# A change to a kernel

A Trainium2 kernel in raw Bass. Each change is traced through the code before it is run; then its result is given, and at the end why.

## The inputs

From the reference program:

~~~python
kernel_name = 'mk_xattn_ffn_d1_seqx_r2_861f9f'
~~~

The reference program's inputs, by name, type and shape:

~~~text
x: float32 [2, 2048, 512]
ctx_1024: float32 [2, 77, 512]
L0_xattn_Wq: float32 [512, 512]
L0_xattn_bq: float32 [512]
L0_xattn_Wk: float32 [512, 512]
L0_xattn_bk: float32 [512]
L0_xattn_Wv: float32 [512, 512]
L0_xattn_bv: float32 [512]
L0_xattn_Wo: float32 [512, 512]
L0_xattn_bo: float32 [512]
L0_ffn_w_gate: float32 [1408, 512]
L0_ffn_w_up: float32 [1408, 512]
L0_ffn_w_down: float32 [512, 1408]
~~~

## The kernel

This version passes the check below. Parts that the changes do not touch are left out, as marked.

~~~python
from contextlib import ExitStack
import numpy as np
import concourse.bass as bass
from concourse import mybir
F32 = mybir.dt.float32
F32R = mybir.dt.float32r
BF16 = mybir.dt.bfloat16
I16 = mybir.dt.int16
ACT = mybir.ActivationFunctionType
ALU = mybir.AluOpType
AX = mybir.AxisListType
P = 128
B, SEQ, E = 2, 2048, 512
CTX = 77
HEADS, HD = 16, 32
FF = 1408
EC = E // P
FC = FF // P
T = B * SEQ // P
# ... lines 20 to 24 left out
S_HEADS = 6
S_PARTS = [(0, 0, 4), (1, 4, 6), (1, 6, 8), (2, 8, 12), (3, 12, 16)]
HALF_HEADS = HEADS // 2
HALF_ROWS = HALF_HEADS * CTX
PV_CHUNKS = -(-HALF_ROWS // P)
VW = HD + 1
def pv_chunk(k):
    lo, hi = k * P, min((k + 1) * P, HALF_ROWS)
    return hi - lo, lo // CTX, (hi - 1) // CTX
PLACED = sum(pv_chunk(k)[2] - pv_chunk(k)[1] + 1 for k in range(PV_CHUNKS))
# ... lines 35 to 44 left out
GU_N = 352
GU = FF // GU_N
HQ_GROUPS = [(0, 4), (4, 8), (8, FC)]
# ... lines 48 to 50 left out
def reached(value):
    return not isinstance(value, int) or value > 0
def bcast(ap, n):
    return ap.unsqueeze(2).to_broadcast([ap.shape[0], ap.shape[1], n])
# ... lines 55 to 57 left out
    def __init__(self, lo=None, hi=None):
        self.cols = slice(lo, hi)
        self.blocks = slice(lo and lo // BLK, hi and hi // BLK)
ALL = Part()
class Quant:
    def __init__(self, ctx, nc, name, n):
        nb = n // BLK
        sb = lambda s, shape, dt=F32: ctx.enter_context(nc.sbuf_tensor(f"{name}_{s}", shape, dt))
        sem = lambda s: ctx.enter_context(nc.semaphore(f"{name}_{s}"))
# ... lines 67 to 73 left out
    def block_max(self, v, src, part=ALL):
        v.tensor_reduce(self.amax[:, part.blocks], blocks(src[:, part.cols]), AX.X, ALU.max,
                        apply_absolute_value=True).then_inc(self.amax_ready, 1)
    def block_scale(self, v, done, factor=1.0 / QMAX, part=ALL):
# ... lines 78 to 80 left out
    def invert(self, v, done, part=ALL):
        v.wait_ge(self.scale_ready, done)
        v.reciprocal(self.inv[:, part.blocks], self.scale[:, part.blocks]).then_inc(self.inv_ready, 1)
    def negate(self, v, done, factor=1.0, part=ALL):
# ... lines 85 to 87 left out
    def divide(self, v, done, src, part=ALL):
# ... lines 89 to 91 left out
    def shift(self, s, done, part=ALL):
        s.wait_ge(self.z_ready, done)
        s.activation(self.magic[:, part.cols], self.z[:, part.cols], ACT.Copy, scale=ULP_SHIFT).then_inc(self.shifted_ready, 1)
    def make_magic(self, v, done, part=ALL):
# ... lines 96 to 98 left out
    def add_magic(self, v, done, part=ALL):
# ... lines 100 to 102 left out
    def take_magic(self, v, done, part=ALL):
# ... lines 104 to 106 left out
    def rescale(self, v, done, out, part=ALL):
# ... lines 108 to 110 left out
def split_matmuls(pe, out, pairs, rhs_slice=None):
    n = len(pairs)
    last = None
    for i, (lh, ll, rh, rl) in enumerate(pairs):
        pe.matmul(out, lh, rh, start=(i == 0), stop=False)
        pe.matmul(out, lh, rl, start=False, stop=False)
        last = pe.matmul(out, ll, rh, start=False, stop=(i == n - 1))
# ... lines 118 to 121 left out
class Setup:
    def __init__(self, nc):
        with ExitStack() as sctx:
            def row(*tiles):
                sctx.enter_context(nc.sbuf_tensor(f"kept_{tiles[0][0]}", [P, KEPT], F32))
                made = [sctx.enter_context(nc.sbuf_tensor(name, shape, F32)) for name, shape in tiles]
                used = sum(int(np.prod(shape[1:])) for _, shape in tiles)
                sctx.enter_context(nc.sbuf_tensor(f"left_{tiles[0][0]}", [P, ROOM - used], F32))
                return made
# ... lines 131 to 138 stand in the diff
        self.setup = Setup(nc)
        self.wguh, self.wgul = sb("wguh", [P, EC, 2 * FF], F32R), sb("wgul", [P, EC, 2 * FF], F32R)
        self.ident = sb("ident", [P, P])
        self.half_neg, self.eps = sb("half_neg", [P, 1]), sb("eps", [P, 1])
        self.minus_one, self.over_qmax = sb("minus_one", [P, 1]), sb("over_qmax", [P, 1])
        self.xin = sb("xin", [P, RING, E])
# ... lines 145 to 148 left out
        self.xn_ps = ctx.enter_context(nc.psum_tensor("xn_ps", [P, 512], F32))
        self.x1_stored, self.wd_stored = ctx.enter_context(nc.semaphore("x1_stored")), ctx.enter_context(nc.semaphore("wd_stored"))
GU_PIECES = 2 * FC
PIECES = GU_PIECES + FC
class FfnInput:
    def __init__(self, ctx, nc, k):
        sb = lambda name, shape: ctx.enter_context(nc.sbuf_tensor(name, shape, F32))
        sem = lambda name: ctx.enter_context(nc.semaphore(name))
# ... lines 157 to 165 left out
    def x1(self, t):
        return self.k.xin[:, (t + T) % RING, :]
# ... lines 168 to 171 left out
    def norm_stats(self, dve, t):
        dve.wait_ge(self.x1_loaded, 16 * (t + 1))
        dve.bn_stats(self.stats[:], self.x1(t)).then_inc(self.stats_ready, 1)
        dve.wait_ge(self.stats_ready, 1)
        dve.wait_ge(self.stats_ready, t + 1)
        dve.bn_aggr(self.mv[:], self.stats[:]).then_inc(self.mv_ready, 1)
# ... lines 178 to 193 left out
    def block_max(self, dve, t):
        dve.wait_ge(self.xc_ready, t + 1)
        self.quant.block_max(dve, self.k.xn[:])
# ... lines 197 to 207 left out
    def transpose(self, pe, t):
        pe.wait_ge(self.xq_ready, t + 1)
        if reached(t):
            pe.wait_ge(self.xql_ready, t)
        for c in range(EC):
            last = pe.transpose(self.k.xn_ps[:, c * P:(c + 1) * P], self.k.w_q[:, c * P:(c + 1) * P], self.k.ident[:])
        last.then_inc(self.xqT_done, 1)
    def high(self, act, t):
        act.wait_ge(self.xqT_done, t + 1)
        act.activation(self.k.xnh[:].rearrange("p c k -> p (c k)"), self.k.xn_ps[:], ACT.Copy).then_inc(self.xqh_ready, 1)
    def low(self, dve, t):
        dve.wait_ge(self.xqh_ready, t + 1)
        dve.tensor_tensor(self.k.xnl[:].rearrange("p c k -> p (c k)"), self.k.xn_ps[:],
                          self.k.xnh[:].rearrange("p c k -> p (c k)").bitcast(F32), ALU.subtract).then_inc(self.xql_ready, 1)
def attention(nc, k, f, x, ctx_in, Wq, bq, Wk, bk, Wv, bv, Wo, bo, w_gate, w_up, w_down, x1_dram, wd_dram):
    with ExitStack() as ctx:
        sb = lambda name, shape, dt=F32: ctx.enter_context(nc.sbuf_tensor(name, shape, dt))
        ps = lambda name, shape: ctx.enter_context(nc.psum_tensor(name, shape, F32))
        sem = lambda name: ctx.enter_context(nc.semaphore(name))
        TP = 3
        ident = k.ident
        ident16 = sb("ident16", [P, P], BF16)
        mask = sb("mask", [P, CTX], BF16)
# ... lines 231 to 248 stand in the diff
            kp = sps("kp", [P, 2, 512])
            sps("under_s", [P, 512])
            tp = sps("tp", [P, TP, E])
        q = sb("q", [P, E])
# ... lines 253 to 258 left out
        x1 = sb("x1", [P, 2, E])
        woh, wol = sb("woh", [P, EC, E], F32R), sb("wol", [P, EC, E], F32R)
        att = sb("att", [P, E])
        ath, atl = sb("ath", [P, EC, P], F32R), sb("atl", [P, EC, P], F32R)
        wd_out = sb("wd_out", [P, 2, 2, E], F32R)
        q_ps = ps("q_ps", [P, 512])
# ... lines 265 to 277 stand in the diff
        xb_ready = sem("xb_ready")
        xnT_done, xnh_ready, xnl_ready = sem("xnT_done"), sem("xnh_ready"), sem("xnl_ready")
        q_done, q_copied, qT_done, q_ready = sem("q_done"), sem("q_copied"), sem("qT_done"), sem("q_ready")
        s_done, smax_ready, nsmax_ready, probs_ready = (sem(n) for n in ("s_done", "smax_ready", "nsmax_ready", "probs_ready"))
        pT_done, pT_ready = sem("pT_done"), sem("pT_ready")
        pv_done, rsum_ready, att_ready = sem("pv_done"), sem("rsum_ready"), sem("att_ready")
        atT_done, ath_ready, atl_ready = sem("atT_done"), sem("ath_ready"), sem("atl_ready")
        wo_done, x1_ready, x1_stored = sem("wo_done"), sem("x1_ready"), k.x1_stored
        wq_ready, wT_done = sem("wq_ready"), sem("wT_done")
# ... lines 287 to 289 left out
        LAST = T + 1
# ... lines 291 to 305 left out
        def _(sp):
# ... lines 307 to 315 left out
            def load_piece(n):
# ... lines 317 to 320 left out
                if n < GU_PIECES:
                    src = (w_gate, w_up)[n // FC].rearrange("(f p) d -> f p d", p=P)[n % FC]
                    dst = w_in[:, n % 2, :]
                else:
                    c = n - GU_PIECES
                    src = w_down.rearrange("(r p) f -> p r f", p=P)[:, :, c * P:(c + 1) * P]
                    dst = w_in[:, n % 2, :].rearrange("p (r f) -> p r f", f=P)
                sp.dma_start(dst, src).then_inc(piece_loaded, 16)
            def store_piece(n):
# ... lines 330 to 332 left out
                if c >= 1:
                    sp.wait_ge(wd_stored, 16 * c)
# ... lines 335 to 350 stand in the diff
            for t in range(2, RING):
# ... lines 352 to 366 stand in the diff
                store(t)
                if t + RING < T:
                    load(t + RING)
                else:
                    f.load(sp, t + RING - T, x1_t[t + RING - T])
# ... lines 372 to 374 left out
        def _(pool):
            def row_scale(t):
                pool.wait_ge(mv_ready, t + 1)
                if reached(t):
                    pool.wait_ge(rstd_ready, t)
                pool.tensor_tensor(veps[:], mv[:, 1:2], k.eps[:], ALU.add).then_inc(veps_ready, 1)
                pool.wait_ge(veps_ready, t + 1)
                pool.tensor_tensor(rstd[:], veps[:], k.half_neg[:], ALU.pow).then_inc(rstd_ready, 1)
# ... lines 383 to 385 left out
            def divide_piece(n):
                wquant.divide(pool, n + 1, w_in[:, n % 2, :])
            def rescale_piece(n):
                if reached(n):
                    pool.wait_ge(wT_done, n)
                wquant.rescale(pool, n + 1, w_q[:]).then_inc(wq_ready, 1)
# ... lines 392 to 398 left out
            pool.memset(ident[:], 0.0).then_inc(ident_zero, 1)
            pool.memset(mask[:], 0.0).then_inc(ident_zero, 1)
            pool.wait_ge(ident_zero, 2)
            pool.affine_select(out=ident[:], in_=ident[:], compare_op=ALU.not_equal, fill=1.0, base=0,
                               pattern=[[-1, P]], channel_multiplier=1).then_inc(ident_ready, 1)
            pool.affine_select(out=mask[:], in_=mask[:], compare_op=ALU.is_ge, fill=MASKED, base=0,
                               pattern=[[-1, CTX]], channel_multiplier=1).then_inc(const_ready, 1)
            pool.memset(k.half_neg[:], -0.5).then_inc(const_ready, 1)
            pool.memset(k.eps[:], LN_EPS).then_inc(pool_consts, 1)
# ... lines 408 to 430 stand in the diff
                f.scalars(pool, t)
        @block.tensor
        def _(pe):
# ... lines 434 to 442 stand in the diff
                            pe.wait_ge(wtl_ready, lows_of(n - TP + 1))
                    if i == 3 and n % TP < 2:
                        pe.wait_ge(v_ready, n % TP + 1)
                    for c in range(EC):
# ... lines 447 to 474 stand in the diff
                if reached(a):
                    pe.wait_ge(q_ready, a)
# ... lines 477 to 481 left out
            def transpose_q(a):
                pe.wait_ge(q_copied, a + 1)
                for c in range(EC):
                    last = pe.transpose(q_ps[:, c * P:(c + 1) * P], q[:, c * P:(c + 1) * P], ident[:])
                last.then_inc(qT_done, 1)
            def transpose_piece(n):
                pe.wait_ge(wq_ready, n + 1)
                if isinstance(n, int):
                    pe.wait_ge(xnl_ready, (1, 2, 2)[n] if n < 3 else min(n, T))
                    if n == 2:
                        pe.wait_ge(wl_ready, 2)
                else:
                    pe.wait_ge(xnl_ready, n)
                for c in range(4):
                    last = pe.transpose(xn_ps[:, c * P:(c + 1) * P], w_q[:, c * P:(c + 1) * P], ident[:])
                last.then_inc(wT_done, 1)
            def transpose_att(t):
# ... lines 499 to 501 left out
                for c in range(EC):
                    last = pe.transpose(w_ps[:, c * P:(c + 1) * P], att[:, c * P:(c + 1) * P], ident[:])
                last.then_inc(atT_done, 1)
            def transpose_probs(t):
                pe.wait_ge(probs_ready, S_BANKS * (t + 1))
                for i in range(2 * PV_CHUNKS):
                    half, c = divmod(i, PV_CHUNKS)
                    rows = pv_chunk(c)[0]
# ... lines 510 to 513 left out
            def transpose_xn(t):
# ... lines 515 to 519 left out
                for c in range(EC):
                    last = pe.transpose(xn_ps[:, c * P:(c + 1) * P], xn[:, c * P:(c + 1) * P], ident[:])
# ... lines 522 to 527 left out
            def scores(a):
# ... lines 529 to 535 left out
                for i, (c, h0, h1) in enumerate(S_PARTS):
# ... lines 537 to 541 left out
                    last = pe.matmul(out, qt[:, c, :], kbd[:, b, c, (h0 % 4) * CTX:(h0 % 4 + h1 - h0) * CTX],
                                     start=not causal, stop=True)
                    if i in (1, 3, 4):
                        last.then_inc(s_done, 1)
            def probs_v(t):
                pe.wait_ge(pT_ready, S_BANKS * (t + 1))
                if reached(t):
# ... lines 549 to 557 stand in the diff
                        i = half * PV_CHUNKS + c
                        last = pe.matmul(o_ps[:, half, h0 * VW:(h1 + 1) * VW], probsT[0:rows, i, :],
                                         vbd[0:rows, b, half, c, 0:(h1 - h0 + 1) * VW],
                                         start=(c == 0), stop=(c == PV_CHUNKS - 1), skip_group_check=True)
                    last.then_inc(pv_done, 1)
# ... lines 563 to 568 stand in the diff
                    transpose_probs(a - 1)
                if valid(a):
# ... lines 571 to 587 left out
            weight_transposed(1)
            transpose_xn(0)
# ... lines 590 to 604 stand in the diff
            def att_high(t):
                act.wait_ge(atT_done, t + 1)
                if reached(t):
                    act.wait_ge(wo_done, t)
                act.activation(ath[:].rearrange("p c k -> p (c k)"), w_ps[:], ACT.Copy).then_inc(ath_ready, 1)
# ... lines 610 to 614 left out
            def piece_high(n, down):
                act.wait_ge(wT_done, n + 1)
                if down:
                    c = n - GU_PIECES
                    if isinstance(c, int) and c >= 2:
                        act.wait_ge(wd_stored, 16 * (c - 1))
                    if not isinstance(c, int):
                        act.wait_ge(wd_stored, 16 * (c - 1))
                    dst = wd_out[:, c % 2, 0, :].rearrange("p (c k) -> p c k", k=P)
                else:
                    dst = k.wguh[:, :, bass.ds(n * P, P)]
                act.activation(dst, xn_ps[:].rearrange("p (c k) -> p c k", k=P), ACT.Copy).then_inc(wh_ready, 1)
# ... lines 627 to 639 left out
            def exps(t):
                if reached(t):
                    act.wait_ge(pT_done, S_BANKS * t)
                for bank in range(S_BANKS):
                    act.wait_ge(nsmax_ready, S_BANKS * t + bank + 1)
                    heads = range(bank * S_HEADS, min((bank + 1) * S_HEADS, HEADS))
                    for h in heads:
                        o = (h % S_HEADS) * CTX
                        last = act.activation(probs[:, h * CTX:(h + 1) * CTX], s_ps[:, bank, o:o + CTX], ACT.Exp,
                                              bias=nsmax[:, h:h + 1], scale=SCALE)
                    last.then_inc(probs_ready, 1)
            def iteration(a, n, down=None):
                down = n >= GU_PIECES if isinstance(n, int) else down
# ... lines 653 to 671 left out
                if piece(n):
                    piece_high(n, down)
                if first_input(a, 0):
                    act.wait_ge(q_done, T)
                    f.high(act, 0)
            def weight_high(i):
# ... lines 678 to 712 stand in the diff
        @block.vector
        def _(dve):
            def att_low(t):
# ... lines 716 to 718 left out
                dve.tensor_tensor(atl[:].rearrange("p c k -> p (c k)"), w_ps[:],
                                  ath[:].rearrange("p c k -> p (c k)").bitcast(F32), ALU.subtract).then_inc(atl_ready, 1)
            def q_bias(t):
                dve.wait_ge(qT_done, t + 1)
                if reached(t):
                    dve.wait_ge(s_done, S_BANKS * t)
                dve.tensor_tensor(qt[:], q_ps[:].rearrange("p (c k) -> p c k", k=P), bcast(bqc[:], P), ALU.add).then_inc(q_ready, 1)
# ... lines 726 to 735 left out
            def score_max(t):
                if reached(t):
                    dve.wait_ge(probs_ready, S_BANKS * t)
                for bank in range(S_BANKS):
                    h0, h1 = bank * S_HEADS, min((bank + 1) * S_HEADS, HEADS)
                    dve.wait_ge(s_done, S_BANKS * t + bank + 1)
                    dve.tensor_reduce(smax[:, h0:h1],
                                      s_ps[:, bank, 0:(h1 - h0) * CTX].rearrange("p (h s) -> p h s", s=CTX),
                                      AX.X, ALU.max).then_inc(smax_ready, 1)
                    dve.wait_ge(smax_ready, S_BANKS * t + bank + 1)
                    dve.tensor_scalar(nsmax[:, h0:h1], smax[:, h0:h1], -SCALE, None, ALU.mult).then_inc(nsmax_ready, 1)
# ... lines 747 to 757 left out
            def norm_stats(t):
                dve.wait_ge(x_loaded, 16 * (t + 1))
                dve.bn_stats(stats[:], xin[:, t % RING, :]).then_inc(stats_ready, 1)
                dve.wait_ge(stats_ready, 1)
                dve.wait_ge(stats_ready, t + 1)
                dve.bn_aggr(mv[:], stats[:]).then_inc(mv_ready, 1)
            def norm_apply(t):
                dve.wait_ge(rstd_ready, t + 1)
                if reached(t):
                    dve.wait_ge(xnT_done, t)
                dve.tensor_scalar(xn[:], xin[:, t % RING, :], mv[:, 0:1], rstd[:, 0:1],
                                  ALU.subtract, ALU.mult).then_inc(xn_ready, 1)
            def piece_low(n, down):
                dve.wait_ge(wh_ready, n + 1)
                if down:
                    c = n - GU_PIECES
                    high, low = (wd_out[:, c % 2, i, :].rearrange("p (c k) -> p c k", k=P) for i in range(2))
                else:
                    high, low = (w[:, :, bass.ds(n * P, P)] for w in (k.wguh, k.wgul))
                dve.tensor_tensor(low, xn_ps[:].rearrange("p (c k) -> p c k", k=P), high.bitcast(F32),
                                  ALU.subtract).then_inc(wl_ready, 1)
            def iteration(a, n, down=None):
# ... lines 780 to 826 left out
                if piece(n):
                    piece_low(n, down)
                if first_input(a, 0):
                    f.low(dve, 0)
            def biases():
                dve.wait_ge(small_done, 1)
# ... lines 833 to 838 stand in the diff
                    dve.wait_ge(wth_ready, n + 1)
                    dve.tensor_tensor(lo[:, n % EC, :], tp[:, n % TP, :], hi[:, n % EC, :].bitcast(F32),
                                      ALU.subtract).then_inc(wtl_ready, 1)
            def piece_scales(n):
                dve.wait_ge(piece_loaded, 16 * (n + 1))
                wquant.block_max(dve, w_in[:, n % 2, :])
                if reached(n):
                    dve.wait_ge(wq_ready, n)
                wquant.block_scale(dve, n + 1)
                wquant.invert(dve, n + 1)
                wquant.negate(dve, n + 1)
            def piece_rounded(n):
                wquant.make_magic(dve, n + 1)
                wquant.add_magic(dve, n + 1)
                wquant.take_magic(dve, n + 1)
            dve.wait_ge(ident_ready, 1)
# ... lines 855 to 878 stand in the diff
def feed_forward(nc, k, f, x1_dram, wd_dram, st_dram, out):
    with ExitStack() as ctx:
        sb = lambda name, shape, dt=F32: ctx.enter_context(nc.sbuf_tensor(name, shape, dt))
        sem = lambda name: ctx.enter_context(nc.semaphore(name))
        ident = k.ident
        wd = sb("wd", [P, 2, FC, E], F32R)
        silu = sb("silu", [P, 2, GU_N])
        hid = sb("hid", [P, FF])
        hqf = sb("hqf", [P, FC, P])
        hqh, hql = sb("hqh", [P, FC, P], F32R), sb("hql", [P, FC, P], F32R)
        y = sb("y", [P, 2, E])
        hquant = Quant(ctx, nc, "hquant", FF)
# ... lines 891 to 895 left out
        ps = lambda name, shape: ctx.enter_context(nc.psum_tensor(name, shape, F32))
        g_ps = ps("g_ps", [P, 2, 512])
        u_ps = ps("u_ps", [P, 2, 512])
        hq_ps = ps("hq_ps", [P, 2, 4, P])
        d_ps = ps("d_ps", [P, E])
        wd_loaded = sem("wd_loaded")
        xqh, xql, xquant = k.xnh, k.xnl, k.quant
        gate_done, up_done, silu_ready, hid_ready = (sem(n) for n in ("gate_done", "up_done", "silu_ready", "hid_ready"))
        cols_ready, rows_done, rows_ready = sem("cols_ready"), sem("rows_done"), sem("rows_ready")
        rows_stored, wide_loaded, hgt_loaded = sem("rows_stored"), sem("wide_loaded"), sem("hgt_loaded")
        hqf_ready, hqh_ready, hql_ready = sem("hqf_ready"), sem("hqh_ready"), sem("hql_ready")
        last_ready, lastT_done, lasth_ready, lastl_ready = (sem(n) for n in (
            "last_ready", "lastT_done", "lasth_ready", "lastl_ready"))
        down_done, y_ready, y_stored = sem("down_done"), sem("y_ready"), sem("y_stored")
        x1_t = x1_dram.rearrange("(t p) d -> t p d", p=P)
        out_t = out.rearrange("b (t p) d -> (b t) p d", p=P)
        NG = len(HQ_GROUPS)
        END = T - 1
        lasth, lastl = (w[:, 0, 0:FF].rearrange("p (c k) -> p c k", k=P) for w in (k.wguh, k.wgul))
        FIRST_PART, LAST_PART = Part(None, 2 * GU_N), Part(2 * GU_N, None)
        def looped(t):
# ... lines 917 to 930 stand in the diff
        def _(sp):
            def store(t):
                sp.wait_ge(y_ready, t + 1)
# ... lines 934 to 970 left out
        def _(pe):
# ... lines 972 to 988 left out
            def scales_transposed(t):
# ... lines 990 to 992 left out
                pe.transpose(hq_ps[0:FB, 0, 0, :], scale_cols[:], ident[:]).then_inc(rows_done, 1)
            def last_transposed(g):
                pe.wait_ge(last_ready, 1 if g == 0 else 2)
                if g < 2:
                    pe.wait_ge(rows_ready, END)
                else:
                    pe.wait_ge(lastl_ready, g - 1)
                c0, c1 = HQ_GROUPS[g]
# ... lines 1001 to 1024 stand in the diff
                    up(a, 0)
                if looped(a - 1):
# ... lines 1027 to 1031 left out
                    up(a, 2)
                    gate(a, 3)
                if valid(a + 1):
# ... lines 1035 to 1048 stand in the diff
                act.wait_ge(gate_done, GU * t + c + 1)
                if reached(GU * t + c - 1):
                    act.wait_ge(hid_ready, GU * t + c - 1)
                act.activation(silu[:, c % 2, :], g_ps[:, c % 2, 0:GU_N], ACT.Silu).then_inc(silu_ready, 1)
            def turn_scales(t):
                act.wait_ge(hquant.scale_ready, t + 1)
                if reached(t):
                    act.wait_ge(rows_done, t)
                act.activation(scale_cols[:].rearrange("p (b c) -> p b c", c=FC),
                               hquant.scale[:].rearrange("p (c b) -> p b c", c=FC), ACT.Copy).then_inc(cols_ready, 1)
            def scale_rows_out(t):
                act.wait_ge(rows_done, t + 1)
                if reached(t):
                    act.wait_ge(rows_stored, 16 * t)
# ... lines 1063 to 1071 stand in the diff
                act.activation(lasth[:, c0:c1, :], hq_ps[:, g % 2, 0:c1 - c0, :], ACT.Copy).then_inc(lasth_ready, 1)
            def iteration(a):
                if valid(a + 1) and reached(a):
                    f.centre(act, a + 1)
# ... lines 1076 to 1083 stand in the diff
                    hq_high(a - 2)
                if valid(a):
                    silu_of_gate(a, 0)
# ... lines 1087 to 1091 left out
                if is_end(a):
                    hquant.shift(act, T, FIRST_PART)
                if valid(a):
                    silu_of_gate(a, 3)
# ... lines 1096 to 1105 stand in the diff
                dve.wait_ge(silu_ready, GU * t + c + 1)
                dve.wait_ge(up_done, GU * t + c + 1)
                dve.tensor_tensor(hid[:, c * GU_N:(c + 1) * GU_N], u_ps[:, c % 2, 0:GU_N], silu[:, c % 2, :],
                                  ALU.mult).then_inc(hid_ready, 1)
            def grid(t):
                dve.wait_ge(hquant.sum_ready, t + 1)
                if reached(t):
                    dve.wait_ge(hgt_loaded, 16 * t)
                dve.scalar_tensor_tensor(out=hg[:], in0=hquant.magic[:], scalar=ULP_FLOOR, in1=hquant.z[:],
                                         op0=ALU.max, op1=ALU.subtract).then_inc(hquant.grid_ready, 1)
            def hq_full(t):
                dve.wait_ge(hgt_loaded, 16 * (t + 1))
                dve.wait_ge(wide_loaded, 16 * (P // BLK) * (t + 1))
# ... lines 1119 to 1132 stand in the diff
                hquant.divide(dve, done, hid[:], part)
            def round_last(part, done):
                hquant.make_magic(dve, done, part)
                hquant.add_magic(dve, done, part)
                hquant.take_magic(dve, done, part)
                hquant.rescale(dve, done, hquant.z[:], part).then_inc(last_ready, 1)
            def add_residual(t):
# ... lines 1140 to 1146 stand in the diff
                if h:
                    hquant.block_max(dve, hid[:])
                if x:
                    f.norm_stats(dve, a + 1)
                if h:
                    if reached(a - 1):
                        dve.wait_ge(cols_ready, a - 1)
                    hquant.block_scale(dve, done)
# ... lines 1155 to 1162 stand in the diff
                    add_residual(a - 3)
                if x:
                    f.block_max(dve, a + 1)
# ... lines 1166 to 1183 left out
                if looped(a - 2):
                    hq_low(a - 2)
                if valid(a):
                    gate_times_up(a, 2)
# ... lines 1188 to 1206 stand in the diff
    st_dram = nc.dram_tensor("st_dram", (P // BLK, FC * P), F32, kind="Internal").ap()
    with ExitStack() as ctx:
        k = Shared(ctx, nc)
        f = FfnInput(ctx, nc, k)
        attention(nc, k, f, x, ctx_in, Wq, bq, Wk, bk, Wv, bv, Wo, bo, w_gate, w_up, w_down, x1_dram, wd_dram)
# ... lines 1212 to 1228 left out
~~~

## The check

Each version is built for the chip and then run in the instruction-level simulator with its race detector on. The run must end, and the outputs must be finite and agree with the reference within bounds. A version can fail by a data race, a semaphore race, a deadlock, NaN or inf, wrong values, a read of memory that it has not written, or a refusal by the build. The simulator fills memory that was never written with NaN and refuses most reads of bytes that still belong to an earlier tile.

## Change 1, to the kernel above

~~~diff
--- before.py
+++ after.py
@@ -131,8 +131,7 @@
             self.w_nat = [row((f"w_nat{i}", [P, EC, E]))[0] for i in range(4)]
             self.wkt, self.wvt = row(("wkt", [P, EC, E]))[0], row(("wvt", [P, EC, E]))[0]
             self.cin, self.ctxT = row(("cin", [CTX, B, E]), ("ctxT", [P, EC, B, CTX]))
-            self.bk_row, self.bv_row, self.bias_nat, self.ones = row(
-                ("bk_row", [1, E]), ("bv_row", [1, E]), ("bias_nat", [EC, P]), ("ones", [1, B * CTX]))
+            self.bv_all, self.bias_nat = row(("bv_all", [CTX, E]), ("bias_nat", [EC, 2, P]))
 class Shared:
     def __init__(self, ctx, nc):
         sb = lambda name, shape, dt=F32: ctx.enter_context(nc.sbuf_tensor(name, shape, dt))
@@ -231,18 +230,19 @@
         vext = sb("vext", [CTX, B, 2, HALF_HEADS, VW])
         wqh, wql = sb("wqh", [P, EC, E], F32R), sb("wql", [P, EC, E], F32R)
         bqc = sb("bqc", [P, EC])
+        bkc = sb("bkc", [P, EC])
         bo_all = sb("bo_all", [P, E])
         kbd = sb("kbd", [P, B, EC, 4 * CTX])
         vbd = sb("vbd", [P, B, 2, PV_CHUNKS, PV_HEADS * VW])
         xin, xn, xnh, xnl, w_q, wquant, xn_ps = k.xin, k.xn, k.xnh, k.xnl, k.w_q, k.quant, k.xn_ps
         w_in = sb("w_in", [P, 2, E])
-        x_loaded, piece_loaded, v_placed = sem("x_loaded"), sem("piece_loaded"), sem("v_placed")
+        x_loaded, piece_loaded, v_placed = sem("x_loaded"), sem("piece_loaded"), [sem(f"v_placed{b}") for b in range(B)]
         stats = sb("stats", [P, 6])
         mv = sb("mv", [P, 2])
         veps = sb("veps", [P, 1])
         rstd = sb("rstd", [P, 1])
         w_nat, wkt, wvt, cin, ctxT = k.setup.w_nat, k.setup.wkt, k.setup.wvt, k.setup.cin, k.setup.ctxT
-        bk_row, bv_row, bias_nat, ones = k.setup.bk_row, k.setup.bv_row, k.setup.bias_nat, k.setup.ones
+        bv_all, bias_nat = k.setup.bv_all, k.setup.bias_nat
         with ExitStack() as sctx:
             sps = lambda name, shape, dt=F32: sctx.enter_context(nc.psum_tensor(name, shape, dt))
             sps("under_q", [P, 512])
@@ -265,13 +265,13 @@
         s_ps = ps("s_ps", [P, S_BANKS, 512])
         o_ps = ps("o_ps", [P, 2, 512])
         w_ps = ps("w_ps", [P, 512])
-        w_loaded, in_loaded, bias_loaded = [sem(f"w_loaded{i}") for i in range(4)], sem("in_loaded"), sem("bias_loaded")
+        w_loaded, in_loaded = [sem(f"w_loaded{i}") for i in range(5)], sem("in_loaded")
         ident_zero, ident_ready, const_ready = sem("ident_zero"), sem("ident_ready"), sem("const_ready")
         wt_done, wth_ready, wtl_ready = sem("wt_done"), sem("wth_ready"), sem("wtl_ready")
         small_done, small_ready = sem("small_done"), sem("small_ready")
         k_done, kbd_ready = sem("k_done"), sem("kbd_ready")
         v_done, v_ready = sem("v_done"), sem("v_ready")
-        rows_loaded = sem("rows_loaded")
+        rows_loaded, bv_loaded = sem("rows_loaded"), sem("bv_loaded")
         zeroed, pool_consts = sem("zeroed"), sem("pool_consts")
         stats_ready, mv_ready, veps_ready, rstd_ready, xn_ready = (sem(n) for n in (
             "stats_ready", "mv_ready", "veps_ready", "rstd_ready", "xn_ready"))
@@ -335,16 +335,18 @@
                 sp.dma_start(wd_dram[:, :, c, :], wd_out[:, c % 2].bitcast(F32)).then_inc(wd_stored, 16)
             def load_weight(i, w):
                 sp.dma_start(w_nat[i][:], w.rearrange("(c p) d -> p c d", p=P)).then_inc(w_loaded[i], 16)
-            load_weight(0, Wk)
+            for d, loaded in ((0, w_loaded[0]), (E // 2, w_loaded[4])):
+                sp.dma_start(w_nat[0][:, :, d:d + E // 2],
+                             Wk.rearrange("(c p) d -> p c d", p=P)[:, :, d:d + E // 2]).then_inc(loaded, 16)
             sp.dma_start(cin[:], ctx_in.rearrange("b s d -> s b d")).then_inc(in_loaded, 16)
-            sp.dma_start(bias_nat[:], bq.rearrange("(c p) -> c p", p=P)).then_inc(in_loaded, 16)
-            for dst, row in ((bk_row, bk), (bv_row, bv)):
-                sp.dma_start(dst[:], row.rearrange("(a n) -> a n", a=1)).then_inc(bias_loaded, 16)
+            for i, row in enumerate((bq, bk)):
+                sp.dma_start(bias_nat[:, i, :], row.rearrange("(c p) -> c p", p=P)).then_inc(in_loaded, 16)
             load(0)
             load_weight(1, Wq)
             load_piece(0)
             load(1)
             load_weight(2, Wv)
+            sp.dma_start(bv_all[:], bv.rearrange("(a n) -> a n", a=1).to_broadcast(bv_all.shape)).then_inc(bv_loaded, 16)
             sp.dma_start(bo_all[:], bo.rearrange("(a n) -> a n", a=1).to_broadcast(bo_all.shape)).then_inc(rows_loaded, 16)
             load_piece(1)
             load_weight(3, Wo)
@@ -352,15 +354,16 @@
                 load(t)
             load_piece(2)
             load_piece(3)
-            sp.wait_ge(v_ready, B)
             sp.wait_ge(const_ready, 3)
             sp.wait_ge(zeroed, 2)
-            for c in range(PV_CHUNKS):
-                rows, h0, h1 = pv_chunk(c)
-                for h in range(h0, h1 + 1):
-                    lo, hi = max(h * CTX, c * P), min((h + 1) * CTX, c * P + rows)
-                    sp.dma_start(vbd[lo - c * P:hi - c * P, :, :, c, (h - h0) * VW:(h - h0 + 1) * VW],
-                                 vext[lo - h * CTX:hi - h * CTX, :, :, h, :]).then_inc(v_placed, 16)
+            for b in range(B):
+                sp.wait_ge(v_ready, b + 1)
+                for c in range(PV_CHUNKS):
+                    rows, h0, h1 = pv_chunk(c)
+                    for h in range(h0, h1 + 1):
+                        lo, hi = max(h * CTX, c * P), min((h + 1) * CTX, c * P + rows)
+                        sp.dma_start(vbd[lo - c * P:hi - c * P, b, :, c, (h - h0) * VW:(h - h0 + 1) * VW],
+                                     vext[lo - h * CTX:hi - h * CTX, b, :, h, :]).then_inc(v_placed[b], 16)
             for t in range(T):
                 if t + 4 < PIECES:
                     load_piece(t + 4)
@@ -408,23 +411,22 @@
             pool.memset(k.minus_one[:], -1.0).then_inc(pool_consts, 1)
             pool.memset(k.over_qmax[:], 1.0 / QMAX).then_inc(pool_consts, 1)
             pool.memset(vext[:, :, :, :, HD:VW], 1.0).then_inc(const_ready, 1)
-            pool.memset(ones[:], 1.0).then_inc(const_ready, 1)
             pool.memset(kbd[:], 0.0).then_inc(zeroed, 1)
             pool.memset(vbd[:], 0.0).then_inc(zeroed, 1)
-            pool.wait_ge(const_ready, 4)
+            pool.wait_ge(const_ready, 3)
             pool.wait_ge(pool_consts, 3)
             row_scale(0)
+            row_scale(1)
             divide_piece(0)
-            row_scale(1)
             rescale_piece(0)
+            divide_piece(1)
             pool.wait_ge(rows_loaded, 16)
             add_bias(0)
+            rescale_piece(1)
+            row_scale(2)
+            divide_piece(2)
             add_bias(1)
-            divide_piece(1)
-            row_scale(2)
-            rescale_piece(1)
             add_bias(2)
-            divide_piece(2)
             rescale_piece(2)
             run(pool, iteration, 1)
             for t in range(2):
@@ -434,9 +436,9 @@
             def lows_of(n):
                 return max(0, min(n - EC, EC)) + max(0, n - 3 * EC)
             def weight_transposed(i):
-                pe.wait_ge(w_loaded[i], 16)
                 for d in range(EC):
                     n = i * EC + d
+                    pe.wait_ge(w_loaded[4 if i == 0 and d >= EC // 2 else i], 16)
                     if n >= TP:
                         pe.wait_ge(wth_ready, n - TP + 1)
                         if reached(lows_of(n - TP + 1)):
@@ -447,28 +449,28 @@
                         last = pe.transpose(tp[:, n % TP, c * P:(c + 1) * P], w_nat[i][:, c, d * P:(d + 1) * P], ident[:])
                     last.then_inc(wt_done, 1)
             def biases():
-                pe.wait_ge(in_loaded, 16 * 2)
+                pe.wait_ge(in_loaded, 16 * 3)
                 for b in range(B):
                     for c in range(EC):
                         pe.transpose(kp[:, b, c * P:c * P + CTX], cin[:, b, c * P:(c + 1) * P], ident[0:CTX, 0:CTX])
-                pe.transpose(s_ps[:, 2, 0:EC], bias_nat[:], ident[0:EC, 0:EC]).then_inc(small_done, 1)
+                for i in range(2):
+                    last = pe.transpose(s_ps[:, 2, 8 * i:8 * i + EC], bias_nat[:, i, :], ident[0:EC, 0:EC])
+                last.then_inc(small_done, 1)
             def keys():
-                pe.wait_ge(small_ready, 2)
+                pe.wait_ge(small_ready, 3)
                 pe.wait_ge(wth_ready, EC)
-                pe.wait_ge(bias_loaded, 16 * 2)
-                pe.wait_ge(const_ready, 4)
                 for c in range(EC):
                     out = kp[:, c // 2, (c % 2) * 256:(c % 2) * 256 + B * CTX]
                     for d in range(EC):
-                        pe.matmul(out, wkt[:, d, c * P:(c + 1) * P], ctxT[:, d, :, :].rearrange("p b s -> p (b s)"),
-                                  start=(d == 0), stop=False)
-                    last = pe.matmul(out, bk_row[0:1, c * P:(c + 1) * P], ones[0:1, :], start=False, stop=True)
+                        last = pe.matmul(out, wkt[:, d, c * P:(c + 1) * P],
+                                         ctxT[:, d, :, :].rearrange("p b s -> p (b s)"),
+                                         start=(d == 0), stop=(d == EC - 1))
                 last.then_inc(k_done, 1)
             def values(b):
                 pe.wait_ge(wth_ready, 3 * EC)
                 for d in range(EC):
-                    pe.matmul(o_ps[0:CTX, b, :], ctxT[:, d, b, :], wvt[:, d, :], start=(d == 0), stop=False)
-                pe.matmul(o_ps[0:CTX, b, :], ones[0:1, 0:CTX], bv_row[0:1, :], start=False, stop=True).then_inc(v_done, 1)
+                    last = pe.matmul(o_ps[0:CTX, b, :], ctxT[:, d, b, :], wvt[:, d, :], start=(d == 0), stop=(d == EC - 1))
+                last.then_inc(v_done, 1)
             def project_q(a):
                 pe.wait_ge(xnh_ready, a + 1)
                 pe.wait_ge(xnl_ready, a + 1)
@@ -549,9 +551,11 @@
                     pe.wait_ge(att_ready, 2 * t)
                 b = t // TB
                 if not reached(t):
-                    pe.wait_ge(v_placed, 16 * PLACED)
+                    pe.wait_ge(v_placed[0], 16 * PLACED)
                     pe.wait_ge(wth_ready, 4 * EC)
                     pe.wait_ge(wtl_ready, 2 * EC)
+                elif isinstance(t, int) and t == 1:
+                    pe.wait_ge(v_placed[1], 16 * PLACED)
                 for half in range(2):
                     for c in range(PV_CHUNKS):
                         rows, h0, h1 = pv_chunk(c)
@@ -563,6 +567,8 @@
             def iteration(a, n, down=None):
                 if valid(a):
                     project_q(a)
+                if isinstance(a, int) and a == 1:
+                    transpose_piece(2)
                 if valid(a - 2):
                     transpose_att(a - 2)
                 if valid(a - 1):
@@ -590,15 +596,14 @@
             keys()
             project_q(0)
             weight_transposed(2)
-            transpose_piece(0)
             transpose_q(0)
             values(0)
+            transpose_piece(0)
+            scores(0)
             transpose_xn(1)
-            scores(0)
             values(1)
+            transpose_piece(1)
             weight_transposed(3)
-            transpose_piece(1)
-            transpose_piece(2)
             run(pe, iteration, 1)
         @block.scalar
         def _(act):
@@ -678,35 +683,18 @@
                 for n in range(i * EC, (i + 1) * EC):
                     act.wait_ge(wt_done, n + 1)
                     act.activation((wkt, wqh, wvt, woh)[i][:, n % EC, :], tp[:, n % TP, :], ACT.Copy).then_inc(wth_ready, 1)
-            def keys():
-                act.wait_ge(k_done, 1)
-                act.wait_ge(zeroed, 1)
-                for b in range(B):
-                    for i in range(4):
-                        r = slice(i * HD, (i + 1) * HD)
-                        last = act.activation(
-                            kbd[r, b, :, i * CTX:(i + 1) * CTX],
-                            kp[r].rearrange("p a (c s) -> p (a c) s", c=2)[:, :, b * CTX:(b + 1) * CTX], ACT.Copy)
-                last.then_inc(kbd_ready, 1)
-            def values(b):
-                act.wait_ge(v_done, b + 1)
-                act.activation(vext[:, b, :, :, 0:HD].rearrange("s a h d -> s (a h) d"),
-                               o_ps[0:CTX, b, :].rearrange("s (h d) -> s h d", d=HD), ACT.Copy).then_inc(v_ready, 1)
             weight_high(0)
             weight_high(1)
             xn_high(0)
             wquant.shift(act, 1)
-            keys()
             q_copy(0)
             weight_high(2)
             piece_high(0, False)
-            values(0)
+            wquant.shift(act, 2)
             xn_high(1)
-            wquant.shift(act, 2)
             exps(0)
-            values(1)
+            piece_high(1, False)
             weight_high(3)
-            piece_high(1, False)
             wquant.shift(act, 3)
             piece_high(2, False)
             run(act, iteration, 1)
@@ -833,6 +821,26 @@
                 dve.tensor_copy(ctxT[:].rearrange("p c b s -> p b c s"),
                                 kp[:].rearrange("p b (c s) -> p b c s", s=P)[:, :, :, 0:CTX]).then_inc(small_ready, 1)
                 dve.tensor_copy(bqc[:], s_ps[:, 2, 0:EC]).then_inc(small_ready, 1)
+                dve.tensor_copy(bkc[:], s_ps[:, 2, 8:8 + EC]).then_inc(small_ready, 1)
+            def keys():
+                dve.wait_ge(k_done, 1)
+                dve.wait_ge(zeroed, 1)
+                dve.wait_ge(small_ready, 3)
+                for b in range(B):
+                    for i in range(4):
+                        r = slice(i * HD, (i + 1) * HD)
+                        last = dve.tensor_tensor(
+                            kbd[r, b, :, i * CTX:(i + 1) * CTX],
+                            kp[r].rearrange("p a (c s) -> p (a c) s", c=2)[:, :, b * CTX:(b + 1) * CTX],
+                            bcast(bkc[r, :], CTX), ALU.add)
+                last.then_inc(kbd_ready, 1)
+            def values(b):
+                if b == 0:
+                    dve.wait_ge(bv_loaded, 16)
+                dve.wait_ge(v_done, b + 1)
+                dve.tensor_tensor(vext[:, b, :, :, 0:HD].rearrange("s a h d -> s (a h) d"),
+                                  o_ps[0:CTX, b, :].rearrange("s (h d) -> s h d", d=HD),
+                                  bv_all[:].rearrange("s (h d) -> s h d", d=HD), ALU.add).then_inc(v_ready, 1)
             def weight_low(i):
                 hi, lo = ((wqh, wql), (woh, wol))[i // 2]
                 for n in range(i * EC, (i + 1) * EC):
@@ -855,24 +863,27 @@
             dve.tensor_copy(ident16[:], ident[:])
             norm_stats(0)
             biases()
-            piece_scales(0)
             norm_apply(0)
-            norm_stats(1)
             weight_low(1)
             xn_low(0)
+            norm_stats(1)
+            piece_scales(0)
+            keys()
+            norm_apply(1)
             piece_rounded(0)
-            norm_apply(1)
+            q_bias(0)
             piece_scales(1)
-            q_bias(0)
+            values(0)
             piece_low(0, False)
+            piece_rounded(1)
+            score_max(0)
             xn_low(1)
-            piece_rounded(1)
             norm_stats(2)
-            score_max(0)
+            piece_scales(2)
+            values(1)
             norm_apply(2)
+            piece_low(1, False)
             weight_low(3)
-            piece_scales(2)
-            piece_low(1, False)
             piece_rounded(2)
             piece_low(2, False)
             run(dve, iteration, 1)
@@ -917,14 +928,23 @@
             return not isinstance(t, int) or 0 <= t < END
         def is_end(t):
             return isinstance(t, int) and t == END
-        LAST = T + 2
+        def is_pen(t):
+            return isinstance(t, int) and t == END - 1
         LOOP_FROM, LOOP_TO = 4, T - 1
+        MID = HQ_GROUPS[1][1]
+        penh, penl = (w[:, 1, 0:FF].rearrange("p (c k) -> p c k", k=P) for w in (k.wguh, k.wgul))
+        def high_of(t):
+            return lasth if is_end(t) else penh if is_pen(t) else hqh[:]
+        def low_of(t):
+            return lastl if is_end(t) else penl if is_pen(t) else hql[:]
+        def sum_of(t):
+            return u_ps[:, 1, :] if is_end(t) else u_ps[:, 0, :] if is_pen(t) else d_ps[:]
         def run(eng, iteration):
             for a in range(LOOP_FROM):
                 iteration(a)
             with eng.Fori(LOOP_FROM, LOOP_TO) as a:
                 iteration(a)
-            for a in range(LOOP_TO, LAST + 1):
+            for a in range(LOOP_TO, T):
                 iteration(a)
         block = ctx.enter_context(nc.Block())
         @block.sync
@@ -1001,24 +1021,28 @@
                 for c in range(c0, c1):
                     transposed = pe.transpose(hq_ps[:, g % 2, c - c0, :], hquant.z[:, c * P:(c + 1) * P], ident[:])
                 transposed.then_inc(lastT_done, 1)
-            def down(t):
-                if reached(t):
-                    pe.wait_ge(y_ready, t)
-                else:
-                    pe.wait_ge(wd_loaded, 16)
-                high, low = (lasth, lastl) if is_end(t) else (hqh, hql)
-                for g, (c0, c1) in enumerate(HQ_GROUPS):
-                    if is_end(t):
-                        pe.wait_ge(lasth_ready, g + 1)
-                        pe.wait_ge(lastl_ready, g + 1)
-                    elif g == 0:
+            def down(t, c0=0, c1=FC):
+                if c0 == 0:
+                    if is_pen(t) or is_end(t):
+                        pe.wait_ge(hid_ready, GU * T)
+                    elif reached(t):
+                        pe.wait_ge(y_ready, t)
+                    else:
+                        pe.wait_ge(wd_loaded, 16)
+                    if not is_end(t):
                         pe.wait_ge(hqh_ready, t + 1)
                         pe.wait_ge(hql_ready, t + 1)
-                    for c in range(c0, c1):
-                        pe.matmul(d_ps[:], high[:, c, :], wd[:, 0, c, :], start=(c == 0), stop=False)
-                        pe.matmul(d_ps[:], high[:, c, :], wd[:, 1, c, :], start=False, stop=False)
-                        summed = pe.matmul(d_ps[:], low[:, c, :], wd[:, 0, c, :], start=False, stop=(c == FC - 1))
-                summed.then_inc(down_done, 1)
+                high, low, total = high_of(t), low_of(t), sum_of(t)
+                for g, (first, end) in enumerate(HQ_GROUPS):
+                    for c in range(max(first, c0), min(end, c1)):
+                        if is_end(t) and c == first:
+                            pe.wait_ge(lasth_ready, g + 1)
+                            pe.wait_ge(lastl_ready, g + 1)
+                        pe.matmul(total, high[:, c, :], wd[:, 0, c, :], start=(c == 0), stop=False)
+                        pe.matmul(total, high[:, c, :], wd[:, 1, c, :], start=False, stop=False)
+                        summed = pe.matmul(total, low[:, c, :], wd[:, 0, c, :], start=False, stop=(c == FC - 1))
+                if c1 == FC:
+                    summed.then_inc(down_done, 1)
             def iteration(a):
                 if valid(a):
                     gate(a, 0)
@@ -1035,14 +1059,15 @@
                     f.transpose(pe, a + 1)
                 if valid(a):
                     up(a, 3)
-                if is_end(a - 1):
-                    last_transposed(0)
-                    last_transposed(1)
                 if valid(a - 2):
                     down(a - 2)
-                if is_end(a - 1):
-                    last_transposed(2)
             run(pe, iteration)
+            last_transposed(0)
+            down(END - 1, 0, MID)
+            last_transposed(1)
+            last_transposed(2)
+            down(END - 1, MID, FC)
+            down(END)
         @block.scalar
         def _(act):
             def silu_of_gate(t, c):
@@ -1063,9 +1088,11 @@
                 act.activation(scale_rows[:], hq_ps[0:FB, 0, 0, :], ACT.Copy).then_inc(rows_ready, 1)
             def hq_high(t):
                 act.wait_ge(hqf_ready, t + 1)
-                if reached(t):
+                if is_pen(t):
+                    act.wait_ge(up_done, GU * T)
+                elif reached(t):
                     act.wait_ge(down_done, t)
-                act.activation(hqh[:], hqf[:], ACT.Copy).then_inc(hqh_ready, 1)
+                act.activation(high_of(t), hqf[:], ACT.Copy).then_inc(hqh_ready, 1)
             def last_high(g):
                 act.wait_ge(lastT_done, g + 1)
                 c0, c1 = HQ_GROUPS[g]
@@ -1076,8 +1103,6 @@
                 if looped(a - 1):
                     turn_scales(a - 1)
                     hquant.shift(act, a)
-                if is_end(a - 1):
-                    hquant.shift(act, T + 1, LAST_PART)
                 if valid(a + 1) and reached(a):
                     xquant.shift(act, PIECES + a + 2)
                 if looped(a - 2):
@@ -1096,10 +1121,12 @@
                 if valid(a + 1):
                     act.wait_ge(up_done, GU * (a + 1))
                     f.high(act, a + 1)
-                if is_end(a - 1):
-                    for g in range(NG):
-                        last_high(g)
             run(act, iteration)
+            hq_high(END - 1)
+            last_high(0)
+            hquant.shift(act, T + 1, LAST_PART)
+            last_high(1)
+            last_high(2)
         @block.vector
         def _(dve):
             def gate_times_up(t, c):
@@ -1119,14 +1146,13 @@
                 dve.tensor_tensor(hqf[:], hgt[:], scale_wide[:], ALU.mult).then_inc(hqf_ready, 1)
             def hq_low(t):
                 dve.wait_ge(hqh_ready, t + 1)
-                dve.tensor_tensor(hql[:], hqf[:], hqh[:].bitcast(F32), ALU.subtract).then_inc(hql_ready, 1)
+                dve.tensor_tensor(low_of(t), hqf[:], high_of(t).bitcast(F32), ALU.subtract).then_inc(hql_ready, 1)
             def last_low(g):
                 dve.wait_ge(lasth_ready, g + 1)
                 c0, c1 = HQ_GROUPS[g]
                 dve.tensor_tensor(lastl[:, c0:c1, :], hq_ps[:, g % 2, 0:c1 - c0, :], lasth[:, c0:c1, :].bitcast(F32),
                                   ALU.subtract).then_inc(lastl_ready, 1)
-            def quantise_last(part, done):
-                hquant.block_max(dve, hid[:], part)
+            def divide_last(part, done):
                 hquant.block_scale(dve, done, part=part)
                 hquant.invert(dve, done, part=part)
                 hquant.negate(dve, done, part=part)
@@ -1140,7 +1166,7 @@
                 dve.wait_ge(down_done, t + 1)
                 if reached(t - 1):
                     dve.wait_ge(y_stored, 16 * (t - 1))
-                dve.tensor_tensor(y[:, t % 2, :], d_ps[:], f.x1(t), ALU.add).then_inc(y_ready, 1)
+                dve.tensor_tensor(y[:, t % 2, :], sum_of(t), f.x1(t), ALU.add).then_inc(y_ready, 1)
             def iteration(a):
                 h, x = looped(a - 1), valid(a + 1) and reached(a)
                 done = a
@@ -1155,8 +1181,6 @@
                     hquant.invert(dve, done)
                     hquant.negate(dve, done)
                     hquant.divide(dve, done, hid[:])
-                if is_end(a - 1):
-                    quantise_last(LAST_PART, T + 1)
                 if looped(a - 2):
                     hq_full(a - 2)
                 if valid(a - 3):
@@ -1188,19 +1212,27 @@
                 if is_end(a):
                     dve.wait_ge(hid_ready, GU * a + 2)
                     dve.wait_ge(cols_ready, END)
-                    quantise_last(FIRST_PART, T)
+                    hquant.block_max(dve, hid[:], FIRST_PART)
+                    divide_last(FIRST_PART, T)
                     round_last(FIRST_PART, T)
+                    hq_full(END - 1)
                 if valid(a):
                     gate_times_up(a, 3)
                 if valid(a + 1):
                     f.low(dve, a + 1)
-                if is_end(a - 1):
-                    round_last(LAST_PART, T + 1)
-                    for g in range(NG):
-                        last_low(g)
                 if valid(a):
                     dve.wait_ge(hid_ready, GU * (a + 1))
             run(dve, iteration)
+            hquant.block_max(dve, hid[:], LAST_PART)
+            hq_low(END - 1)
+            divide_last(LAST_PART, T + 1)
+            last_low(0)
+            round_last(LAST_PART, T + 1)
+            add_residual(T - 3)
+            last_low(1)
+            last_low(2)
+            add_residual(T - 2)
+            add_residual(T - 1)
 def program(nc, x, ctx_in, Wq, bq, Wk, bk, Wv, bv, Wo, bo, w_gate, w_up, w_down, out):
     x1_dram = nc.dram_tensor("x1_dram", (B * SEQ, E), F32, kind="Internal").ap()
     wd_dram = nc.dram_tensor("wd_dram", (P, 2, FC, E), F32, kind="Internal").ap()
~~~

### Trace

1. Inventory, in diff order.
- Setup row 8: `bv_all` [77,512] and `bias_nat` [4,2,128] replace the one-row biases and `ones`.
- Attention: `bkc` is added, `v_placed` becomes a list of B, `w_loaded` has 5 entries, `bv_loaded` replaces `bias_loaded`.
- SP: Wk in two halves, two bias rows, `bv_all` broadcast, `vbd` placement split by b.
- Pool: `ones` gone, `const_ready` 4→3, reordered.
- PE: K and V biases leave the matmuls, reordered, `transpose_piece(2)` moves into iteration 1.
- ACT loses `keys`/`values`; DVE gains them; both reordered.
- FFN: run ends at a=31; tile 30 (pen) uses wguh/wgul chunk 1 and u_ps bank 0, tile 31 uses u_ps bank 1; the tail is written out.

2. Setup space and loads. The row uses 512+256=768 words against 512+512+128+154=1306 before, so `left_` grows. `in_loaded` gets cin, bq, bk: 48, and PE waits `16 * 3`. Wk: d=0,1 read columns 0..255 (`w_loaded[0]`), d=2,3 read 256..511 (`w_loaded[4]`). Each half has its own semaphore, so no partial count can mislead.

3. Small biases. PE transposes bq to s_ps bank 2 columns 0..3 and bk to 8..11; `small_done` follows the last. DVE makes three `small_ready` increments; PE `keys` waits 3, so kp and the bias bank have been read before they are rewritten.

4. DVE `keys`: in0 is PSUM kp[r] as [32,4,77], in1 is `bcast(bkc[r, :], CTX)` [32,4,77], output kbd [32,4,77]; one PSUM input, all starting at partition 32i. It waits `k_done`, `zeroed` 1 and `small_ready` 3, the last covering the same-engine read of bkc and, later, bqc. `values`: one PSUM and one SBUF input, [77,16,32], after `bv_loaded` 16. Legal.

5. Removed waits. PE lost `const_ready` 4, which covered `ones` but also `mask`, used by causal scores. Is mask still ordered? Pool waits `const_ready, 3` (mask, half_neg, vext are exactly three), then `row_scale(0)` raises `rstd_ready`, DVE `norm_apply(0)` waits it and raises xn_ready, which feeds the transpose of xn. DVE `keys` also follows zeroed. The mask is therefore behind a chain of semaphores before scores(0).

6. PSUM aliasing. xn_ps is bank 0, under_q/q_ps 1, kp 2-3, under_s 4, tp 5-7; then s_ps 2-4, o_ps 5-6, w_ps 7. `values(b)` writes o_ps bank b over tp slot b: it waits `wth_ready` 12, and n=10 in weight_transposed(2) already waited lows_of(8)=4. weight_transposed(3): n=12 waits v_ready 1, n=13 waits 2. The increments now come from DVE after its reads, so the old guard still fits.

7. First trips, deadlock hunt. Pool `row_scale(1)` now stands before `divide_piece(0)`: it needs mv_ready 2 from DVE norm_stats(1), which needs only xn_low(0). No piece work lies before that. DVE then runs piece_scales(0), keys, norm_apply(1) (rstd_ready 2), piece_rounded(0) (ACT shift 1 sits before q_copy). q_bias(0) needs q_copy, then PE weight_transposed(2) with ACT weight_high(2): both advance. piece_scales(1) needs wq_ready 1 from Pool, whose magic input is ready.

8. Continuing: transpose_piece(0) → ACT piece_high(0) → shift(2), fed by Pool divide_piece(1) → DVE piece_rounded(1) → score_max(0), whose scores(0) precedes transpose_xn(1) on PE. Then xn_low(1), norm_stats(2), piece_scales(2) (wq_ready 2 from rescale_piece(1)), values(1), norm_apply(2) (Pool row_scale(2) follows rescale_piece(1)), piece_low(1). ACT does exps(0), then piece_high(1), then weight_high(3), matching PE. No cycle appears.

9. `transpose_piece(2)` after project_q(1): it waits wq_ready 3, xnl_ready 2, wl_ready 2. wq_ready 3 needs piece_rounded(2), behind weight_low(3) on DVE and shift(3) behind weight_high(3). Thus tp is drained before later PE work. ACT waits wT_done 3 in piece_high(2); project_q(1) needs only q_ready 1 and x1's highs and lows among its printed waits.

10. Does piece 1 overwrite w_nat[3]? piece_high(1) writes wguh columns 128..255 and now precedes weight_transposed(3). The setup rows begin after KEPT words; w_nat's 2048 words bound KEPT by 768. KEPT's value is in a left-out line; at 256 or more this is safe, at 128 it would be a race. The printed lines prove only that piece 0 fitted. This stays open, not a finding.

11. `v_placed`: PLACED transfers for each b, 16·PLACED each. SP waits v_ready b+1 and const_ready 3, zeroed 2. PE waits list entry 0 at t=0 and entry 1 at t=1; b becomes 1 only at t=16. The total count is waited on for each list entry.

12. FFN iteration 31: looped(30) quantises tile 30 with done=31; down(29) and add_residual(28) run. FIRST_PART waits hid_ready 126 and cols_ready 31. Then `hq_full(END - 1)` waits SP's loads of tile 30. Could SP be behind store(29)? The old DVE order had hq_full(30) before add_residual(29), so a passing SP order must serve tile 30's loads first. ACT's earlier read of hqf is closed by hq_low(29), which waited hqh_ready 30; hq_low(29)'s own read is closed by DVE's wait for amax_ready 32 in divide_last, raised by a block_max issued after it.

13. Pen buffers. ACT `hq_high(30)` writes wguh[:,1,0:1408] after `up_done, GU * T` = 128. The last up follows gate(31,3) on PE, and the skill's TensorE page says matmuls complete in program order; gate reads are over. penl follows hqh_ready 31. u_ps: down(30) waits hid_ready 128, so DVE has read both banks.

14. Tail order. PE: last_transposed(0) (last_ready 1, rows_ready 31), down(30, 0..8) (hqh, hql 31), last_transposed(1) (last_ready 2), (2) (lastl_ready 1), down(30, 8..11), down(31). ACT: hq_high(30), last_high(0), shift(33), last_high(1), (2). DVE: block_max LAST, hq_low(30), divide_last, last_low(0), round_last, add_residual(29), last_low(1), (2), residuals 30, 31. Each wait is met by something earlier. The transposes between the halves write hq_ps banks, so the sum in u_ps bank 0 keeps its bits.

15. Counts: down_done 30, 31, 32 come from down(29), (30, final half), (31). DVE reads u_ps bank 0 while down(31) writes bank 1. amax_ready 33 comes from the moved block_max. LAST is removed; SP and Pool bodies are left out, so whether they lean on `run` past 31 is not visible.

16. Weighing. No printed line fails. The riskiest new access is the pen write over wguh chunk 1, closed by `act.wait_ge(up_done, GU * T)`; KEPT and the unseen SP loop remain as residual risk, a race being the likeliest form. The forecast is a pass.

Verdict before the run: it passes the check (chance of passing: 77 in 100).

### Result

The version passed the check. It also gave the right result on a Trainium2 chip.

## Why change 1 passed

A near version failed with a semaphore race:

~~~text
SemaphoreRace: PE (I-917) waits for semaphore $125 v_placed >= 192, which can be met by SP (I-83) (incremented it to 16), SP (I-84) (incremented it to 32), SP (I-85) (incremented it to 48), SP (I-86) (incremented it to 64), SP (I-87) (incremented it to 80), SP (I-88) (incremented it to 96), SP (I-89) (incremented it to 112), SP (I-90) (incremented it to 128), SP (I-91) (incremented it to 144), SP (I-92) (incremented it to 160), SP (I-93) (incremented it to 176), SP (I-94) (incremented it to 192) and also by SP (I-96) (incremented it to 208), SP (I-97) (incremented it to 224), SP (I-98) (incremented it to 240), SP (I-99) (incremented it to 256), SP (I-100) (incremented it to 272), SP (I-101)  [cut]
~~~

From that version to this one:

~~~diff
--- before.py
+++ after.py
@@ -237,5 +237,5 @@
         xin, xn, xnh, xnl, w_q, wquant, xn_ps = k.xin, k.xn, k.xnh, k.xnl, k.w_q, k.quant, k.xn_ps
         w_in = sb("w_in", [P, 2, E])
-        x_loaded, piece_loaded, v_placed = sem("x_loaded"), sem("piece_loaded"), sem("v_placed")
+        x_loaded, piece_loaded, v_placed = sem("x_loaded"), sem("piece_loaded"), [sem(f"v_placed{b}") for b in range(B)]
         stats = sb("stats", [P, 6])
         mv = sb("mv", [P, 2])
@@ -364,5 +364,5 @@
                         lo, hi = max(h * CTX, c * P), min((h + 1) * CTX, c * P + rows)
                         sp.dma_start(vbd[lo - c * P:hi - c * P, b, :, c, (h - h0) * VW:(h - h0 + 1) * VW],
-                                     vext[lo - h * CTX:hi - h * CTX, b, :, h, :]).then_inc(v_placed, 16)
+                                     vext[lo - h * CTX:hi - h * CTX, b, :, h, :]).then_inc(v_placed[b], 16)
             for t in range(T):
                 if t + 4 < PIECES:
@@ -552,9 +552,9 @@
                 b = t // TB
                 if not reached(t):
-                    pe.wait_ge(v_placed, 16 * PLACED)
+                    pe.wait_ge(v_placed[0], 16 * PLACED)
                     pe.wait_ge(wth_ready, 4 * EC)
                     pe.wait_ge(wtl_ready, 2 * EC)
                 elif isinstance(t, int) and t == 1:
-                    pe.wait_ge(v_placed, 16 * B * PLACED)
+                    pe.wait_ge(v_placed[1], 16 * PLACED)
                 for half in range(2):
                     for c in range(PV_CHUNKS):
~~~

The place most easily broken is the split placement of `vbd`. The earlier kernel sent PLACED = 12 DMAs, each covering both b, on one `v_placed`. PE waited for all of them, 16·12 = 192, so no other increment existed to meet the wait.

The change sends 24 DMAs, 12 per b, and PE's t = 0 wait must mean "all of b = 0". The near version kept one semaphore. The message says PE's `v_placed >= 192` can be met by I-83 to I-94 (16 to 192), and also by I-96 onward (208 and up). The first twelve are likely the b = 0 transfers and the later ones b = 1; SP's `sp.wait_ge(v_ready, b + 1)` orders only their issue.

The deciding rule is in the message and on the Trainium skill's DMA page: completions are not FIFO per issuing engine, and two DMAs in flight on one semaphore can fill each other's count. So 192 would not prove that b = 0 had landed. Here `.then_inc(v_placed[b], 16)` gives each batch its own count. `pe.wait_ge(v_placed[0], 16 * PLACED)` and, at t = 1, `pe.wait_ge(v_placed[1], 16 * PLACED)` each ask for that batch's full total. The near version on a chip: not run.

The trace in hindsight. Step 11 decided it: each list entry gets 16·PLACED = 192 and PE waits for that total. It did not spell out that one shared count would let b = 1 completions stand in for b = 0, and step 16 ranked the pen write as riskier.

Step 7 is false in saying `norm_stats(1)` "needs only xn_low(0)": it also waits `x_loaded` 32. The deadlock conclusion is unharmed.

Steps 10, 12 and 15 rested on left-out lines (KEPT and ROOM, SP's FFN loop, Pool's body), and step 11's t = 16 on the unprinted TB. The pass settles that the simulator found no race from piece 1's earlier write and no hang from SP or Pool; KEPT's value stays unprinted.

To carry over. When a batch of DMAs that one wait covered in full is split so that a consumer starts after the first part, check that each part has its own semaphore waited to its full total, or that the later part's increments are ordered after that wait or after the first part's increments, since issue order does not order completions.
